# A change to a kernel

A Trainium2 kernel in raw Bass. Each change is traced through the code before it is run; then its result is given, and at the end why.

## The inputs

From the reference program:

~~~python
kernel_name = 'mk_gnn_preln_d4_gnn_r16_37f8c3'
~~~

The reference program's inputs, by name, type and shape:

~~~text
x: float32 [3125, 64]
src: int32 [103125]
dst: int32 [103125]
edge_attr_32: float32 [103125, 32]
edge_attr_64: float32 [103125, 64]
edge_weight: float32 [103125]
edge_weight_n2: float32 [103125]
L0_gnn_W: float32 [64, 64]
L0_gnn_b: float32 [64]
L0_gnn_deg_coeff: float32 [2]
L0_gnn_coeff_param: float32 [3]
L0_gnn_scale_param: float32 [1]
L1_gnn_We: float32 [32, 64]
L1_gnn_be: float32 [64]
L1_gnn_W1: float32 [64, 64]
L1_gnn_b1: float32 [64]
L1_gnn_W2: float32 [64, 64]
L1_gnn_b2: float32 [64]
L1_gnn_eps_gin: float32 []
L1_gnn_gamma: float32 [64]
L1_gnn_beta: float32 [64]
L2_gnn_node_ln_w: float32 [64]
L2_gnn_node_ln_b: float32 [64]
L2_gnn_node_W: float32 [32, 64]
L2_gnn_node_b: float32 [32]
L2_gnn_edge_ln_w: float32 [64]
L2_gnn_edge_ln_b: float32 [64]
L2_gnn_edge_W: float32 [32, 64]
L2_gnn_edge_b: float32 [32]
L2_gnn_red_ln_w: float32 [64]
L2_gnn_red_ln_b: float32 [64]
L2_gnn_red_W: float32 [64, 64]
L2_gnn_red_b: float32 [64]
L3_gnn_W_l: float32 [64, 384]
L3_gnn_W_r: float32 [64, 384]
L3_gnn_att: float32 [6, 64]
L3_gnn_bias: float32 [64]
~~~

## The kernel

This version passes the check below. Parts that the changes do not touch are left out, as marked.

~~~python
import numpy as np
from contextlib import ExitStack, contextmanager
import concourse.bass as bass
from concourse import mybir
F32 = mybir.dt.float32
I32 = mybir.dt.int32
F16 = mybir.dt.float16
BF16 = mybir.dt.bfloat16
ALU = mybir.AluOpType
ACT = mybir.ActivationFunctionType
AX = mybir.AxisListType.X
DVE = mybir.EngineType.DVE
SP = mybir.EngineType.SP
P = 128
N = 3125
E = 103125
D = 64
B = 8
ROWS = B * P
BATCHES = -(-E // (2 * ROWS)) * 2
TILES = BATCHES * B
PAIRS = BATCHES // 2
NB = -(-(N + P) // P)
NPAD = NB * P
# ... lines 25 to 30 left out
H = 6
HP = H // 2
HALF = D // 2
WH = D + 1
ZH = D + 2
FAR = -1.0e30
class Ctx:
# ... lines 38 to 41 left out
    def sb(self, name, shape, dtype=F32):
        return self.stack.enter_context(self.nc.sbuf_tensor(self.phase + name, shape, dtype))
    def ps(self, name, shape, dtype=F32):
        return self.stack.enter_context(self.nc.psum_tensor(self.phase + name, shape, dtype))
    def sem(self, name):
        self.used.append(self.nc.alloc_semaphore(self.phase + name))
        return self.used[-1]
    def sems(self, *names):
        return [self.sem(n) for n in names]
# ... lines 51 to 60 left out
class Chain:
    def __init__(self, engine, sem):
        self.engine, self.sem, self.count = engine, sem, 0
    def __call__(self, ins):
        self.count += 1
        ins.then_inc(self.sem, 1)
        self.engine.wait_ge(self.sem, self.count)
# ... lines 68 to 87 left out
def wait_past(engine, sem, value):
    if not isinstance(value, int) or value > 0:
        engine.wait_ge(sem, value)
def over(ap, n):
    return ap.unsqueeze(2).to_broadcast([ap.shape[0], ap.shape[1], n])
def rows_over(ap, n):
    return ap.unsqueeze(1).to_broadcast([ap.shape[0], n, ap.shape[1]])
def tiles3(ap, a=B):
    return ap.rearrange("p (a b) -> p a b", a=a)
def setup(nc, k, ins):
    with Ctx(nc, "setup_") as c:
# ... lines 99 to 128 left out
        with nc.Block() as block:
# ... lines 130 to 158 left out
            def _(dve):
# ... lines 160 to 199 left out
                step(dve.tensor_scalar(k.eWw[:, :], k.eW[:, :], k.elw[:, :], None, ALU.mult))
                step(dve.tensor_scalar(k.rWw[:, :], k.rW[0:D, :], k.rlw[:, :], None, ALU.mult))
                step(dve.tensor_copy(k.elb_col[:, :], k.elb[:, 0:1].to_broadcast([D, P])))
                step(dve.tensor_copy(k.rlb_col[:, :], k.rlb[:, 0:1].to_broadcast([D, P])))
# ... lines 204 to 211 left out
                step(dve.memset(att[:, :, D], 1.0))
                step(dve.memset(att[:, :, D + 1], -1.0))
        with nc.psum_tensor("fold", [P, 512], F32) as fold, nc.Block() as block:
# ... lines 215 to 221 stand in the diff
                          start=True, stop=True).then_inc(done, 1)
            @block.vector
            def _(dve):
# ... lines 225 to 232 stand in the diff
    return ap.rearrange("p (q b) -> p b q", b=NB)[:, b, :]
class Norm:
# ... lines 235 to 239 left out
    def dve(self, dve, step, out, in_, tmp, relu=False):
# ... lines 241 to 243 left out
        step(dve.scalar_tensor_tensor(out, over(s[:, 0, :], D), -1.0 / D, in_, ALU.mult, ALU.add))
# ... lines 245 to 248 left out
        if relu:
            step(dve.scalar_tensor_tensor(out, out, 0.0, over(s[:, 3, :], D), ALU.max, ALU.mult))
        else:
            step(dve.tensor_tensor(out, out, over(s[:, 3, :], D), ALU.mult))
# ... lines 253 to 257 left out
def transposed(pe, k, ps, src):
    for b in range(NB):
        last = pe.transpose(ps[0:D, b * P:(b + 1) * P], src[:, b, :], k.ident[:, :])
    return last
def node0(nc, k):
    with Ctx(nc, "node0_") as c:
        step_s, hT_ready, hTs_ready, wh_ready, nsq_ready, nrm_ready, row_ready, stored = c.sems(
# ... lines 265 to 268 left out
        ps = c.ps("node_ps", [P, 4096])
# ... lines 270 to 328 left out
def node2(nc, k):
    with Ctx(nc, "node2_") as c:
# ... lines 331 to 336 left out
        ps = c.ps("node_ps", [P, 4096])
        chunks = [(o, min(512, NPAD - o)) for o in range(0, NPAD, 512)]
        with nc.Block() as block:
# ... lines 340 to 379 left out
            def _(dve):
# ... lines 381 to 408 left out
                dve.scalar_tensor_tensor(k.wh[:, :, 0:HALF], k.wh[:, :, 0:HALF], 0.01,
                                         k.wh[:, :, 0:HALF], ALU.mult, ALU.max).then_inc(hn_ready, 1)
# ... lines 411 to 422 left out
            def _(sp):
                sp.wait_ge(hn_ready, 1)
                sp.dma_start(k.t_hn.rearrange("(p b) d -> p b d", p=P),
                             k.wh[:, :, 0:HALF]).then_inc(stored, 16)
# ... lines 427 to 432 left out
        ps = c.ps("node_ps", [P, 8, 512])
# ... lines 434 to 466 left out
def node4(nc, k, out):
    L = 1.0507009873554805
    A = 1.6732632423543772
    with Ctx(nc, "node4_") as c:
        step_s, one_summed, two_summed, oT_ready, copied, o_ready, m_ready, e_ready, x_ready, stored = c.sems(
            "dve_step", "summed_by_gpsimd", "summed_by_vector", "heads_t_in_psum", "heads_t_ready", "heads_in_psum", "negative_part_ready", "exp_ready", "x_ready", "out_stored")
        ps = c.ps("node_ps", [P, 4096])
        half = NPAD // 1024 * 512
        oT = k.accT2[0:D, 0:NPAD]
        def part(acc, j):
            return acc[:, j * NPAD:(j + 1) * NPAD]
        with nc.Block() as block:
# ... lines 479 to 496 left out
            def _(act):
                act.wait_ge(oT_ready, 1)
                act.activation(oT[:, 0:half], ps[0:D, 0:half], ACT.Copy).then_inc(copied, 1)
# ... lines 500 to 502 left out
            def _(dve):
# ... lines 504 to 508 left out
                dve.tensor_copy(oT[:, half:NPAD], ps[0:D, half:NPAD]).then_inc(copied, 1)
# ... lines 510 to 527 left out
class Gather:
    def __init__(self, c, k, table, slot, free):
        self.k, self.table, self.slot, self.free = k, table, slot, free
        self.idx = [c.sb(f"gather_idx{h}", [P, B], I32) for h in (0, 1)]
        self.gate = c.sem("pool_gate")
        self.idx_loaded = [c.sem(f"idx_loaded{h}") for h in (0, 1)]
        self.gathered = [c.sem(f"gathered{h}") for h in (0, 1)]
    def load(self, sp, t, h):
        wait_past(sp, self.gathered[h], B * 16 * t)
        sp.dma_start(self.idx[h][:, :], self.k.src_t[:, bass.ds(t * 2 * B + h * B, B)]
                     ).then_inc(self.idx_loaded[h], 16)
    def gather(self, nc, pool, t, h, kept=None):
        n = 2 * t + h + 1
        pool.wait_ge(self.idx_loaded[h], 16 * (t + 1))
        pool.wait_ge(self.free, n)
        if kept:
            wait_past(pool, kept[h], 16 * t)
        pool.sem_inc(self.gate, 1)
        for j in range(B):
            nc.gpsimd.indirect_dma_start(
                self.slot(h, j), None, self.table[:, :],
                bass.IndirectOffsetOnAxis(ap=self.idx[h][:, j:j + 1], axis=0)).then_inc(self.gathered[h], 16)
    def loop(self, nc, pool, kept=None):
        def body(t, last):
            self.gather(nc, pool, t, 0, kept)
            self.gather(nc, pool, t, 1, kept)
        pairs(pool, body)
def window_starts(nc, k, engine, t, h):
# ... lines 556 to 564 stand in the diff
    with Ctx(nc, "edge0_") as c:
        idx = [c.sb(f"gather_idx{q}", [P, PB], I32) for q in (0, 1)]
        g = [c.sb(f"src_rows{q}", [P, PB, WH]) for q in (0, 1)]
        win = [c.sb(f"window{q}", [P, PB, D]) for q in (0, 1)]
        drow = [c.sb(f"dst_row{h}", [P, ROWS], I32) for h in (0, 1)]
        oht = [c.sb(f"onehot_t{h}", [P, ROWS]) for h in (0, 1)]
# ... lines 571 to 582 left out
        idx_loaded = [c.sem(f"idx_loaded{q}") for q in (0, 1)]
        gathered = [c.sem(f"gathered{q}") for q in (0, 1)]
        rows_loaded = [c.sem(f"rows_loaded{h}") for h in (0, 1)]
        win_loaded = [c.sem(f"window_loaded{q}") for q in (0, 1)]
        (oht_ready, wc_ready, wc_read, norm_ready, hi_ready, lo_ready, oh_ready, oh_used, all_summed,
# ... lines 588 to 595 left out
        gate = c.sem("pool_gate")
        with nc.Block() as block:
            @block.sync
            def _(sp):
                def body(t, q, m):
                    wait_past(sp, gathered[q], 16 * PB * m)
                    sp.dma_start(idx[q][:, :], k.src_t[:, bass.ds(t * PB, PB)]).then_inc(idx_loaded[q], 16)
                    for h in (0, 1):
                        wait_past(sp, oht_ready, 2 * t + h - 1)
# ... lines 605 to 613 left out
            def _(pool):
                nc.gpsimd.memset(k.sums_t[:, NR:NPAD], 0.0)
                def body(t, q, m):
# ... lines 617 to 620 left out
                    for j in range(PB):
                        nc.gpsimd.indirect_dma_start(
                            g[q][:, j, :], None, k.t_wh[:, :],
                            bass.IndirectOffsetOnAxis(ap=idx[q][:, j:j + 1], axis=0)).then_inc(gathered[q], 16)
                by_parity(pool, body)
            @block.tensor
            def _(pe):
                def expand(t, q, m, h):
                    pe.wait_ge(win_loaded[q], 16 * PB * (m + 1))
                    pe.wait_ge(oht_ready, 2 * t + h + 1)
                    wait_past(pe, wc_read, 2 * t + h)
                    for j in range(B):
                        mm = pe.matmul(wc[:, j, :], oht[h][:, j * P:(j + 1) * P], win[q][:, h * B + j, :],
                                       start=True, stop=True)
                    mm.then_inc(wc_ready, 1)
                def add_up(t, q, j):
                    pe.wait_ge(oh_ready, PB * t + j + 1)
                    first = isinstance(t, int) and t == 0 and j == 0
                    for i, (o, w) in enumerate(CHUNKS):
                        mm = pe.matmul(acc[:, i, 0:w], halves[q][:, j, :, :].rearrange("p a d -> p (a d)"),
                                       ring[j % RING][:, o:o + w], start=first, stop=False)
                    mm.then_inc(oh_used, 1)
# ... lines 643 to 655 left out
                for i, (o, w) in enumerate(CHUNKS):
                    mm = pe.matmul(acc[:, i, 0:w], k.nothing[:, :], ring[RING - 1][:, o:o + w],
                                   start=False, stop=True)
                mm.then_inc(all_summed, 1)
            @block.scalar
            def _(act):
# ... lines 662 to 673 left out
                def high(t, q):
                    act.wait_ge(v_done, t + 1)
                    wait_past(act, oh_used, PB * (t - 1))
                    act.activation(halves[q][:, :, 0, :], v[:, :, :], ACT.Copy).then_inc(hi_ready, 1)
# ... lines 678 to 691 left out
                act.activation(k.sums_t[:, 0:1536].rearrange("p (a b) -> p a b", a=3), acc[:, 0:3, :],
                               ACT.Copy).then_inc(copied, 1)
            @block.vector
            def _(dve):
                def spread(t, h):
                    dve.wait_ge(rows_loaded[h], 16 * (t + 1))
                    wait_past(dve, wc_ready, 2 * t + h - 1)
                    dve.tensor_tensor(tiles3(oht[h][:, :]), tiles3(drow[h][:, :]),
                                      over(k.win_node[:, bass.ds(t * PB + h * B, B)], P),
                                      ALU.is_equal).then_inc(oht_ready, 1)
                def one(t, q, j):
                    wait_past(dve, oh_used, PB * t + j + 1 - RING)
                    dve.tensor_scalar(ring[j % RING][:, :], k.node_row[:, :], col[q][:, j:j + 1],
                                      mag[q][:, j:j + 1], ALU.is_equal, ALU.mult).then_inc(oh_ready, 1)
# ... lines 706 to 713 left out
                def both_norms(t, q):
                    dve.tensor_tensor(s[:, 1, :], g[q][:, :, D], nrm[q][:, 1, :], ALU.mult).then_inc(norms_done, 1)
                    wait_past(dve, oh_ready, PB * (t - 1))
                    dve.tensor_copy(col[q][:, :], k.src_f[:, bass.ds(t * PB, PB)]).then_inc(col_done, 1)
# ... lines 718 to 835 left out
def accumulate(nc, dve, k, ps, rows, t, h, n, added):
    for j, base in enumerate(window_starts(nc, k, DVE, t, h)):
        dve.wait_ge(added[j - 2], n if j != 1 else n + 1)
        acc = k.acc[j % 2][0:rows, bass.ds(base, P)]
        dve.tensor_tensor(acc, acc, ps[0:rows, j, :], ALU.add).then_inc(added[j], 1)
def edge1(nc, k):
    with Ctx(nc, "edge1_") as c:
        g = [c.sb(f"src_rows{h}", [P, B, D]) for h in (0, 1)]
        ea = [c.sb(f"edge_attr{h}", [32, ROWS]) for h in (0, 1)]
        oh = [c.sb(f"onehot{h}", [P, B, P]) for h in (0, 1)]
# ... lines 846 to 857 stand in the diff
                def body(t, last):
                    for h in (0, 1):
                        ga.load(sp, t, h)
                        sp.wait_ge(m_ready, 2 * t + h + 1)
                        sp.dma_start(ea[h][:, :], k.ea32[bass.ds(2 * t + h, 1)].rearrange("a f e -> (a f) e")
# ... lines 863 to 865 left out
            def _(pool):
                ga.loop(nc, pool)
            @block.tensor
            def _(pe):
                def messages(n, h, tt):
                    pe.wait_ge(msg_ready, n)
                    pe.wait_ge(ea_ready[h], 16 * tt)
                    pe.wait_ge(ga.gathered[h], B * 16 * tt)
                    pe.matmul(m[h][:, :, :], k.ident[:, :], g[h][:, :, :], start=True, stop=False)
                    for j in range(B):
                        mm = pe.matmul(m[h][:, j, :], ea[h][:, j * P:(j + 1) * P], k.We[:, :],
                                       start=False, stop=(j == B - 1))
                    mm.then_inc(m_ready, 1)
# ... lines 879 to 881 left out
                def body(t, last):
                    for h in (0, 1):
# ... lines 884 to 887 left out
                        pe.wait_ge(oh_ready, n)
                        pe.wait_ge(msg_ready, n + 2)
                        for j in range(B):
                            mm = pe.matmul(sp_[h][:, j, :], msg[h][:, j, :], oh[h][:, j, :],
                                           start=True, stop=True)
                        mm.then_inc(sums_ready, 1)
# ... lines 894 to 905 left out
            def _(dve):
                dve.sem_inc(added[B - 2], 1)
# ... lines 908 to 920 stand in the diff
def edge2(nc, k):
    with Ctx(nc, "edge2_") as c:
        cat = [c.sb(f"cat{h}", [P, B, D]) for h in (0, 1)]
# ... lines 924 to 937 stand in the diff
        (hep_ready, sq1, std1_ready, inv1, he_sc, he_b, cat_ready, catTp_ready, catT_ready, rp_ready,
         sq2, std2_ready, inv2, u_sc, u_b, oh_ready, msg_ready, sums_ready, ones_ready) = c.sems(
            "he_in_psum", "squares1_done", "std1_ready", "inverse1_done", "he_scaled", "he_shifted",
            "cat_ready", "cat_t_in_psum", "cat_t_ready", "msg_in_psum", "squares2_done", "std2_ready",
            "inverse2_done", "msg_scaled", "msg_shifted", "onehot_ready", "msg_ready", "sums_in_psum",
# ... lines 943 to 948 stand in the diff
                def body(t, last):
                    for h in (0, 1):
                        ga.load(sp, t, h)
                        wait_past(sp, hep_ready, 2 * t + h - 1)
                        sp.dma_start(ea[h][:, :], k.ea64[bass.ds(2 * t + h, 1)].rearrange("a f e -> (a f) e")
                                     ).then_inc(ea_ready[h], 16)
                pairs(sp, body)
            @block.gpsimd
            def _(pool):
                ga.loop(nc, pool)
            @block.tensor
            def _(pe):
                def edge_part(h, tt):
                    pe.wait_ge(ea_ready[h], 16 * tt)
                    for j in range(B):
                        mm = pe.matmul(hep[:, j, 0:HALF + D], ea[h][:, j * P:(j + 1) * P], k.eR[:, :],
                                       start=True, stop=True)
                    mm.then_inc(hep_ready, 1)
                def sum_up(n, h):
                    pe.wait_ge(msg_ready, n)
                    pe.wait_ge(oh_ready, n)
                    for j in range(B):
                        mm = pe.matmul(sums[:, j, :], msg[h][:, j, :], oh[h][:, j, :], start=True, stop=True)
                    mm.then_inc(sums_ready, 1)
                pe.sem_inc(catTp_ready, 2)
                edge_part(0, 1)
                pe.wait_ge(ones_ready, 1)
                def body(t, first, last):
                    for h in (0, 1):
# ... lines 978 to 989 stand in the diff
                        pe.wait_ge(catT_ready, n)
# ... lines 991 to 997 stand in the diff
                            if not (first and h == 1):
                                pe.wait_ge(added[B - 1], n)
                            sum_up(n - 1, 1 - h)
                ends_apart(pe, body)
                pe.wait_ge(added[B - 1], BATCHES + 1)
                sum_up(BATCHES, 1)
            @block.scalar
            def _(act):
# ... lines 1006 to 1014 left out
                root(hep[:, :, HALF:HALF + D], 0, 1, sq1, std1_ready)
                def body(t, first, last):
# ... lines 1017 to 1023 stand in the diff
                        act.wait_ge(rp_ready, n)
                        root(rp[:, :, D:2 * D], 1, n, sq2, std2_ready)
                ends_apart(act, body)
            @block.vector
# ... lines 1028 to 1035 stand in the diff
                    dve.wait_ge(inv1, n)
# ... lines 1037 to 1043 stand in the diff
                                             ALU.mult, ALU.max).then_inc(cat_ready, 1)
                def message(n, h):
                    dve.wait_ge(std2_ready, n)
                    dve.reciprocal(st[:, 5, :], st[:, 4, :]).then_inc(inv2, 1)
                    dve.wait_ge(inv2, n)
# ... lines 1049 to 1055 stand in the diff
                                             ALU.mult, ALU.max).then_inc(msg_ready, 1)
                def add(n, h, t):
                    dve.wait_ge(sums_ready, n)
                    accumulate(nc, dve, k, sums, D + 1, t, h, n, added)
                def body(t, first, last):
                    for h in (0, 1):
# ... lines 1062 to 1074 stand in the diff
def edge3a(nc, k):
    with Ctx(nc, "edge3a_") as c:
        g = [c.sb(f"src_rows{h}", [P, B, D]) for h in (0, 1)]
        win = [c.sb(f"window{h}", [P, B, D]) for h in (0, 1)]
        drow = [c.sb(f"dst_row{h}", [P, ROWS], I32) for h in (0, 1)]
        oht = [c.sb(f"onehot_t{h}", [P, ROWS]) for h in (0, 1)]
        hcT = [c.sb(f"both_ends_t{h}", [P, ROWS]) for h in (0, 1)]
        terms = c.sb("terms", [P, B, H * ZH])
        scs = [c.sb(f"scores{h}", [P, H, B]) for h in (0, 1)]
        scT = [c.sb(f"scores_t{h}", [H * B, P]) for h in (0, 1)]
# ... lines 1085 to 1090 stand in the diff
        stored = [c.sem(f"scores_stored{h}") for h in (0, 1)]
# ... lines 1092 to 1097 stand in the diff
            def _(sp):
                def load(t, h):
                    n = 2 * t + h + 1
                    sp.wait_ge(hcTp_ready, n)
                    sp.wait_ge(oht_ready, n)
                    sp.dma_start(drow[h][:, :], k.dst_row[bass.ds(2 * t + h, 1), :].to_broadcast([P, ROWS])
                                 ).then_inc(rows_ready[h], 16)
                    for j, base in enumerate(window_starts(nc, k, SP, t, h)):
                        sp.dma_start(win[h][:, j, :], k.t_h3[bass.ds(base, P), :]
                                     ).then_inc(win_ready[h], 16)
                ga.load(sp, 0, 0)
                ga.load(sp, 0, 1)
                load(0, 0)
                load(0, 1)
                def body(t, last):
                    for h in (0, 1):
                        sp.wait_ge(ga.gathered[h], B * 16 * (t + 1))
                        if not last:
                            ga.load(sp, t + 1, h)
                        sp.dma_start(k.kept[bass.ds(2 * t + h, 1)].rearrange("a p (b d) -> (a p) b d", b=B),
# ... lines 1118 to 1121 left out
                for h in (0, 1):
                    sp.wait_ge(kept[h], 16 * PAIRS)
            @block.gpsimd
            def _(pool):
                ga.loop(nc, pool, kept)
            @block.tensor
            def _(pe):
# ... lines 1129 to 1131 left out
                def turn(n, h, tt):
                    pe.wait_ge(hcT_ready, n)
                    pe.wait_ge(oht_ready, n + 2)
# ... lines 1135 to 1138 left out
                    pe.wait_ge(ga.gathered[h], B * 16 * tt)
                    for j in range(B):
                        cols = slice(j * P, (j + 1) * P)
                        mm = pe.matmul(hcTp[0:D, cols], g[h][:, j, :], k.ident[:, :], start=True, stop=True)
                    mm.then_inc(hcTp_ready, 1)
                def project(n, h, q):
                    pe.wait_ge(terms_ready, 4 * (n - 1) + q + 1)
                    for i in (0, 1):
                        j = 2 * q + i
                        mm = pe.matmul(zp[q % 2][:, i, 0:H * ZH], hcT[h][:, j * P:(j + 1) * P],
                                       k.Wz[:, :], start=True, stop=True)
                    mm.then_inc(z_ready, 1)
# ... lines 1151 to 1171 left out
            def _(act):
                act.sem_inc(hcT_ready, 1)
                act.sem_inc(scT_ready, 1)
                def turned(n, h):
                    act.wait_ge(hcTp_ready, n + 2)
                    act.wait_ge(z_ready, 4 * n)
                    act.activation(hcT[h][:, :], hcTp[:, :], ACT.Copy).then_inc(hcT_ready, 1)
                def store(n, h, at, tt):
                    act.wait_ge(scTp_ready, n + 2)
                    wait_past(act, stored[h], 16 * tt)
                    act.activation(scT[h][:, :], scTp[:, :], ACT.Copy).then_inc(scT_ready, 1)
                    act.wait_ge(scT_ready, n + 1)
                    act.dma_start(k.scores_d[:, bass.ds(at, 1)].rearrange("h a b e -> h (a b) e"),
# ... lines 1185 to 1195 left out
                with act.Fori(2, PAIRS - 1) as t:
                    body(t, False, False)
                body(PAIRS - 1, False, True)
                store(BATCHES, 1, BATCHES - 1, PAIRS - 1)
                for h in (0, 1):
                    act.wait_ge(stored[h], 16 * PAIRS)
            @block.vector
            def _(dve):
# ... lines 1204 to 1214 stand in the diff
                    dve.wait_ge(summed, 2 * n + q // 2 + 1)
                    dve.scalar_tensor_tensor(terms[:, 2 * q:2 * q + 2, :], zp[q % 2][:, :, 0:H * ZH], 0.0,
                                             rows_over(k.att_z[:, :], 2), ALU.max, ALU.mult
                                             ).then_inc(terms_ready, 1)
                def sum_terms(n, h, half):
                    dve.wait_ge(terms_ready, 4 * (n - 1) + 2 * half + 4)
                    dve.wait_ge(scTp_ready, n)
                    j = half * B // 2
# ... lines 1223 to 1234 stand in the diff
                            onehot_t(n + 2, h, t + 1)
                        weigh(n, 2)
# ... lines 1237 to 1239 left out
def softmax(nc, k):
# ... lines 1241 to 1243 left out
    with Ctx(nc, "softmax_") as c:
# ... lines 1245 to 1260 left out
        ps = c.ps("carry_ps", [P, 512])
        with nc.Block() as block:
# ... lines 1263 to 1302 left out
            def _(dve):
                step = Chain(dve, step_s)
                passes = [0]
                def scan(out, data, flags, op0, op1, nothing, back, heads=H, ready=None):
# ... lines 1307 to 1318 left out
                    dve.tensor_copy(edge[:, 1, 0:heads], carry[:, 0:1].to_broadcast([Q, heads])).then_inc(edge_ready, 1)
# ... lines 1320 to 1334 left out
                step(dve.tensor_tensor(loop[:, 0, :], ids[:, 1:TILES + 1], src[:, :], ALU.is_equal))
                scan(times, loop, keep, ALU.mult, ALU.add, 0.0, False, 1)
                step(dve.tensor_scalar(times[:, :, :], times[:, :, :], 1.0, None, ALU.is_equal))
# ... lines 1338 to 1352 left out
def edge3b(nc, k):
    POOL_T, ACT_T = range(0, 5), range(5, 8)
    with Ctx(nc, "edge3b_") as c:
        raw = [c.sb(f"alpha_t{h}", [H * B, P]) for h in (0, 1)]
        al = [c.sb(f"alpha{h}", [P, H, B]) for h in (0, 1)]
        st = [c.sb(f"src_rows{h}", [P, B, D]) for h in (0, 1)]
        hp = [c.sb(f"weighted{h}", [P, B, H, D]) for h in (0, 1)]
# ... lines 1360 to 1365 stand in the diff
            "alpha_in_psum", "alpha_ready", "weighted_by_gpsimd",
            "weighted_by_scalar", "onehot_ready", "accumulator_zeroed")
        summed = [c.sem(f"sums_in_psum{j}") for j in range(B)]
        added = [c.sem(f"added{j}") for j in range(B)]
        starts = [0, 0, 0, 0, 1, 1, 1, 2]
        def weigh(engine, h, tiles):
            a, b = tiles[0], tiles[-1] + 1
            rows = st[h][:, a:b, :].unsqueeze(2).to_broadcast([P, b - a, H, D])
            weights = al[h][:, :, a:b].rearrange("p h b -> p b h").unsqueeze(3).to_broadcast([P, b - a, H, D])
            return engine.tensor_tensor(hp[h][:, a:b, :, :], rows, weights, ALU.mult)
        with nc.Block() as block:
            @block.sync
            def _(sp):
                def body(t, last):
                    for h in (0, 1):
                        n = 2 * t + h + 1
                        at = bass.ds(2 * t + h, 1)
# ... lines 1383 to 1417 left out
            def _(pe):
                pe.sem_inc(alp_ready, 2)
                pe.sem_inc(summed[B - 1], 2)
                def alphas(h, tt):
                    pe.wait_ge(raw_ready[h], 16 * tt)
                    pe.matmul(alp[h][:, :], raw[h][:, :], k.ident[0:H * B, 0:H * B], start=True,
                              stop=True).then_inc(alp_ready, 1)
                alphas(0, 1)
                def body(t, last):
                    for h in (0, 1):
# ... lines 1428 to 1430 left out
                        pe.wait_ge(oh_ready, n)
                        pe.wait_ge(hp_pool, n + 2)
                        for j in range(B):
# ... lines 1434 to 1437 left out
                            for i in range(HP):
                                mm = pe.matmul(sums[j % 4][:, i, :],
                                               hp[h][:, j, 2 * i:2 * i + 2, :].rearrange("p a d -> p (a d)"),
                                               oh[h][:, j, :], start=True, stop=True)
                            mm.then_inc(summed[j], 1)
                pairs(pe, body)
            @block.vector
            def _(dve):
# ... lines 1446 to 1449 left out
                def prepare(n, h, t):
                    dve.wait_ge(alp_ready, n + 2)
# ... lines 1452 to 1458 stand in the diff
                def body(t, last):
                    for h in (0, 1):
# ... lines 1461 to 1463 left out
                        for j, base in enumerate(window_starts(nc, k, DVE, t, h)):
                            dve.wait_ge(summed[j], n + 2 if j == B - 1 else n)
                            dve.wait_ge(added[j - 2], n + starts[j - 2] - (j < 2))
                            acc = acc3[j % 2][:, :, bass.ds(base, P)]
                            dve.tensor_tensor(acc, acc, sums[j % 4][:, :, :], ALU.add).then_inc(added[j], 1)
                pairs(dve, body)
def build(nc, ins, out):
    k = Kept()
    dram = lambda name, shape: nc.dram_tensor(name, shape, F32).ap()
    k.t_wh = dram("table_wh", (NPAD, WH))
    k.t_h = dram("table_h", (NPAD, D))
    k.t_hn = dram("table_hn", (NPAD, HALF))
    k.t_h3 = dram("table_h3", (NPAD, D))
    k.kept = dram("kept_rows", (BATCHES, P, B * D))
    k.scores_d = dram("scores_by_head", (H, BATCHES, B, P))
    k.src_run = ins["src_run"]
    k.src_t, k.dst_row, k.ea32, k.ea64, k.dst_seq = (
        ins["src_t"], ins["dst_row"], ins["ea32"], ins["ea64"], ins["dst_seq"])
    with Ctx(nc) as c:
# ... lines 1483 to 1490 left out
        k.dst_rel = c.sb("dst_rel", [P, TILES])
        k.win_node = c.sb("win_node", [P, TILES])
        k.w_pos = c.sb("w_pos", [P, TILES])
        k.w_neg = c.sb("w_neg", [P, TILES])
        k.ident = c.sb("ident", [P, P])
        k.row0 = c.sb("row0", [P, P])
# ... lines 1497 to 1500 left out
        k.center = c.sb("center", [D, D])
        k.W0 = c.sb("W0", [D + 1, D])
        widths = [2, 3, 1, 1, D, HALF, D, D, D, D, D, D, D, D, H * D]
# ... lines 1504 to 1515 left out
        k.nW = c.sb("nW", [D + 1, HALF])
        k.elw = c.sb("elw", [D, 1])
        k.elb = c.sb("elb", [D, 1])
        k.eW = c.sb("eW", [D, HALF])
# ... lines 1520 to 1522 left out
        k.Wz = c.sb("Wz", [P, H * ZH])
        k.att_z = c.sb("att_z", [P, H * ZH])
        k.Wl_h = c.sb("Wl_h", [P, HP, D])
# ... lines 1526 to 1532 stand in the diff
        k.rlb_col = c.sb("rlb_col", [D, P])
        with Ctx(nc, "layer0_") as layer:
            k.node_row = layer.sb("node_row", [P, NR], F16)
            k.nothing = layer.sb("nothing", [P, P], F16)
# ... lines 1537 to 1556 left out
def kernel(x, src, dst, edge_attr_32, edge_attr_64, edge_weight, edge_weight_n2, L0_gnn_W, L0_gnn_b,
# ... lines 1558 to 1564 left out
    def padded(a, rows, fill=0):
        a = np.asarray(a)
        out = np.full((rows,) + a.shape[1:], fill, a.dtype)
        out[:a.shape[0]] = a
        return out
    def by_tile(a, fill=0):
        return np.ascontiguousarray(padded(a, TILES * P, fill).reshape(TILES, P).T)
    def by_batch_t(a):
        a = padded(a, TILES * P)
        return np.ascontiguousarray(a.reshape(BATCHES, ROWS, a.shape[1]).transpose(0, 2, 1))
    def row(a):
        return np.ascontiguousarray(np.asarray(a).reshape(1, -1))
    def vec(a):
        return np.ascontiguousarray(np.asarray(a).reshape(-1))
    def col(a):
        return np.ascontiguousarray(np.asarray(a).reshape(-1, 1))
    seq = np.full((BATCHES + 1) * ROWS, -2, np.int32)
    seq[0] = -1
    seq[1:1 + BATCHES * ROWS] = padded(dst, TILES * P, N)
    arrays = {
        "x": padded(x, NPAD),
        "src_t": by_tile(src), "dst_t": by_tile(dst, N),
        "src_run": padded(src, TILES * P).reshape(P, TILES),
        "dst_row": padded(dst, TILES * P, N).reshape(BATCHES, ROWS), "dst_seq": seq,
        "w_t": by_tile(edge_weight), "w2_t": by_tile(edge_weight_n2),
        "ea32": by_batch_t(edge_attr_32), "ea64": by_batch_t(edge_attr_64),
        "W0": L0_gnn_W, "b0": row(L0_gnn_b),
        "We": L1_gnn_We, "W1": L1_gnn_W1, "b1": col(L1_gnn_b1),
        "W2": L1_gnn_W2, "b2": row(L1_gnn_b2),
        "nWT": np.asarray(L2_gnn_node_W).T, "nb": row(L2_gnn_node_b),
        "elw": col(L2_gnn_edge_ln_w), "elb": col(L2_gnn_edge_ln_b),
        "eWT": np.asarray(L2_gnn_edge_W).T,
        "rlw": col(L2_gnn_red_ln_w), "rlb": col(L2_gnn_red_ln_b),
        "rWT": np.asarray(L2_gnn_red_W).T, "rb": row(L2_gnn_red_b),
        "Wl": L3_gnn_W_l, "Wr": L3_gnn_W_r,
        "vectors": np.concatenate([vec(v) for v in (
# ... lines 1601 to 1605 left out
    arrays = {f"in_{name}": np.ascontiguousarray(a) for name, a in arrays.items()}
    ins = {name[3:]: nc.dram_tensor(name, a.shape, mybir.dt.from_np(a.dtype), kind="ExternalInput").ap()
# ... lines 1608 to 1611 left out
~~~

## The check

Each version is built for the chip and then run in the instruction-level simulator with its race detector on. The run must end, and the outputs must be finite and agree with the reference within bounds. A version can fail by a data race, a semaphore race, a deadlock, NaN or inf, wrong values, a read of memory that it has not written, or a refusal by the build. The simulator fills memory that was never written with NaN and refuses most reads of bytes that still belong to an earlier tile.

## Change 1, to the kernel above

~~~diff
--- before.py
+++ after.py
@@ -215,7 +215,8 @@
             @block.tensor
             def _(pe):
                 pe.matmul(fold[0:D, 0:HALF], k.center[:, :], k.eWw[:, :], start=True, stop=True)
-                pe.matmul(fold[0:D, 64:64 + D], k.center[:, :], k.rWw[:, :], start=True, stop=True)
+                for o in (0, D):
+                    pe.matmul(fold[o:o + D, 64:64 + D], k.center[:, :], k.rWw[:, :], start=True, stop=True)
                 pe.matmul(fold[:, 128:128 + HALF], k.elb_col[:, :], k.eW[:, :],
                           start=True, stop=True)
                 pe.matmul(fold[:, 192:192 + D], k.rlb_col[:, :], k.rW[0:D, :],
@@ -225,8 +226,9 @@
                 dve.wait_ge(done, 1)
                 dve.tensor_copy(k.eR[:, 0:HALF], fold[0:D, 0:HALF])
                 dve.tensor_copy(k.eR[:, HALF:HALF + D], k.center[:, :])
-                dve.tensor_copy(k.rR[:, 0:D], fold[0:D, 64:64 + D])
-                dve.tensor_copy(k.rR[:, D:2 * D], k.center[:, :])
+                dve.tensor_copy(k.rR[:, 0:D], fold[:, 64:64 + D])
+                dve.tensor_copy(k.rR[0:D, D:2 * D], k.center[:, :])
+                dve.tensor_scalar(k.rR[D:P, D:2 * D], k.ident[D:P, D:P], -1.0 / D, None, ALU.add)
                 dve.tensor_tensor(k.ec[:, :], fold[:, 128:128 + HALF], k.eb[:, :], ALU.add)
                 dve.tensor_tensor(k.rc[:, :], fold[:, 192:192 + D], k.rb[:, :], ALU.add)
 def block_columns(ap, b):
@@ -556,9 +558,11 @@
     return nc.values_load_multi_w_load_instructions(
         k.dst_i[0:1, bass.ds(t * 2 * B + h * B, B)], [engine], min_val=0, max_val=N,
         skip_runtime_bounds_check_because="dst is a node's number, 0 to N - 1, or N in the padding")[1]
-def onehot(dve, k, out, t, h):
-    return dve.tensor_tensor(out, over(k.dst_rel[:, bass.ds(t * 2 * B + h * B, B)], P),
-                             rows_over(k.row0[:, :], B), ALU.is_equal)
+def onehot(dve, k, out, t, h, row):
+    a = row.shape[1]
+    own = k.dst_rel[:, bass.ds(t * 2 * B + h * B, B)].unsqueeze(2).unsqueeze(3)
+    return dve.tensor_tensor(out.rearrange("p b (a w) -> p b a w", a=a), own.to_broadcast([P, B, a, P // a]),
+                             row.unsqueeze(1).to_broadcast([P, B, a, P // a]), ALU.is_equal)
 def edge0(nc, k):
     RING = 8
     CHUNKS = [(o, min(512, NR - o)) for o in range(0, NR, 512)]
@@ -846,12 +850,14 @@
         msg = [c.sb(f"msg{h}", [P, B, D]) for h in (0, 1)]
         m = [c.ps(f"msg_ps{h}", [P, B, D]) for h in (0, 1)]
         sp_ = [c.ps(f"sums_ps{h}", [D, B, P]) for h in (0, 1)]
+        row = c.ps("columns_ps", [P, 1, P])
         ea_ready = [c.sem(f"edge_attr_loaded{h}") for h in (0, 1)]
         oh_ready, m_ready, msg_ready, sums_ready = c.sems(
             "onehot_ready", "msg_in_psum", "msg_ready", "sums_in_psum")
         ga = Gather(c, k, k.t_h, lambda h, j: g[h][:, j, :], m_ready)
         added = [c.sem(f"added{j}") for j in range(B)]
         cleared = c.sem("accumulators_cleared")
+        row_ready = c.sem("columns_in_psum")
         with nc.Block() as block:
             @block.sync
             def _(sp):
@@ -908,13 +914,15 @@
                 dve.sem_inc(added[B - 1], 2)
                 for acc in k.acc:
                     dve.memset(acc, 0.0).then_inc(cleared, 1)
-                onehot(dve, k, oh[0][:, :, :], 0, 0).then_inc(oh_ready, 1)
+                dve.tensor_copy(row[:, 0, :], k.row0[:, :]).then_inc(row_ready, 1)
+                dve.wait_ge(row_ready, 1)
+                onehot(dve, k, oh[0][:, :, :], 0, 0, row[:, :, :]).then_inc(oh_ready, 1)
                 dve.wait_ge(cleared, 2)
                 def body(t, last):
                     for h in (0, 1):
                         n = 2 * t + h + 1
                         if not (last and h):
-                            onehot(dve, k, oh[1 - h][:, :, :], t + h, 1 - h).then_inc(oh_ready, 1)
+                            onehot(dve, k, oh[1 - h][:, :, :], t + h, 1 - h, row[:, :, :]).then_inc(oh_ready, 1)
                         dve.wait_ge(sums_ready, n + 2)
                         accumulate(nc, dve, k, sp_[h], D, t, h, n, added)
                 pairs(dve, body)
@@ -924,14 +932,14 @@
         ea = [c.sb(f"edge_attr{h}", [D, ROWS]) for h in (0, 1)]
         oh = [c.sb(f"onehot{h}", [P, B, P]) for h in (0, 1)]
         msg = [c.sb(f"msg{h}", [P, B, D + 1]) for h in (0, 1)]
-        catT = c.sb("cat_t", [D, ROWS])
+        catT = c.sb("cat_t", [P, 4, P])
         junk = c.sb("squares", [P, 2, B, D])
         st = c.sb("stat", [P, 6, B])
         he = c.sb("he_pre", [P, B, HALF])
         he2 = c.sb("he_pre2", [P, B, HALF])
         u, u2 = c.sb("u", [P, B, D]), c.sb("u2", [P, B, D])
         hep = c.ps("he_ps", [P, B, P])
-        catTp = c.ps("cat_t_ps", [D, ROWS])
+        catTp = c.ps("cat_t_ps", [P, 4, P])
         rp = c.ps("msg_ps", [P, B, P])
         sums = c.ps("sums_ps", [D + 1, B, P])
         ea_ready = [c.sem(f"edge_attr_loaded{h}") for h in (0, 1)]
@@ -943,6 +951,9 @@
             "ones_ready")
         ga = Gather(c, k, k.t_hn, lambda h, j: cat[h][:, j, 0:HALF], catTp_ready)
         added = [c.sem(f"added{j}") for j in range(B)]
+        row_ready = c.sem("columns_in_psum")
+        fixed = c.ps("constants_ps", [P, 512])
+        row, ec, rc = fixed[:, 0:P].unsqueeze(1), fixed[:, P:P + HALF], fixed[:, 2 * P:2 * P + D]
         with nc.Block() as block:
             @block.sync
             def _(sp):
@@ -978,12 +989,9 @@
                         n = 2 * t + h + 1
                         pe.wait_ge(ga.gathered[h], B * 16 * (t + 1))
                         pe.wait_ge(cat_ready, n)
-                        for j in range(B):
-                            if j == 0:
-                                mm = pe.matmul(catTp[:, 0:P], cat[h][:, 0, :], k.ident[:, :],
-                                               start=True, stop=True)
-                            else:
-                                mm = pe.transpose(catTp[:, j * P:(j + 1) * P], cat[h][:, j, :], k.ident[:, :])
+                        for i in range(4):
+                            two = cat[h][:, 2 * i:2 * i + 2, :].rearrange("p a d -> p (a d)")
+                            mm = pe.transpose(catTp[:, i, :], two, k.ident[:, :])
                         mm.then_inc(catTp_ready, 1)
                         if not (last and h):
                             edge_part(1 - h, t + 1 + h)
@@ -991,7 +999,8 @@
                         if not (first and h == 0):
                             pe.wait_ge(u_sc, n - 1)
                         for j in range(B):
-                            mm = pe.matmul(rp[:, j, :], catT[:, j * P:(j + 1) * P], k.rR[:, :],
+                            o = j % 2 * D
+                            mm = pe.matmul(rp[:, j, :], catT[o:o + D, j // 2, :], k.rR[o:o + D, :],
                                            start=True, stop=True)
                         mm.then_inc(rp_ready, 1)
                         if not (first and h == 0):
@@ -1017,7 +1026,7 @@
                     for h in (0, 1):
                         n = 2 * t + h + 1
                         act.wait_ge(catTp_ready, n + 2)
-                        act.activation(catT[:, :], catTp[:, :], ACT.Copy).then_inc(catT_ready, 1)
+                        act.activation(catT[:, :, :], catTp[:, :, :], ACT.Copy).then_inc(catT_ready, 1)
                         if not (last and h):
                             act.wait_ge(hep_ready, n + 1)
                             root(hep[:, :, HALF:HALF + D], 0, n + 1, sq1, std1_ready)
@@ -1028,8 +1037,12 @@
             def _(dve):
                 dve.sem_inc(added[B - 2], 1)
                 dve.sem_inc(added[B - 1], 2)
+                dve.tensor_copy(fixed[:, 0:P], k.row0[:, :]).then_inc(row_ready, 1)
+                dve.tensor_copy(ec, k.ec[:, :]).then_inc(row_ready, 1)
+                dve.tensor_copy(rc, k.rc[:, :]).then_inc(row_ready, 1)
                 dve.memset(msg[0][:, :, D], 1.0)
                 dve.memset(msg[1][:, :, D], 1.0).then_inc(ones_ready, 1)
+                dve.wait_ge(row_ready, 3)
                 def edge_row(n, h):
                     dve.wait_ge(std1_ready, n)
                     dve.reciprocal(st[:, 2, :], st[:, 1, :]).then_inc(inv1, 1)
@@ -1037,7 +1050,7 @@
                     dve.tensor_tensor(he[:, :, :], hep[:, :, 0:HALF], over(st[:, 2, :], HALF),
                                       ALU.mult).then_inc(he_sc, 1)
                     dve.wait_ge(he_sc, n)
-                    dve.tensor_tensor(he2[:, :, :], he[:, :, :], rows_over(k.ec[:, :], B),
+                    dve.tensor_tensor(he2[:, :, :], he[:, :, :], rows_over(ec, B),
                                       ALU.add).then_inc(he_b, 1)
                     dve.wait_ge(he_b, n)
                     dve.scalar_tensor_tensor(cat[h][:, :, HALF:D], he2[:, :, :], 0.01, he2[:, :, :],
@@ -1049,7 +1062,7 @@
                     dve.tensor_tensor(u[:, :, :], rp[:, :, 0:D], over(st[:, 5, :], D),
                                       ALU.mult).then_inc(u_sc, 1)
                     dve.wait_ge(u_sc, n)
-                    dve.tensor_tensor(u2[:, :, :], u[:, :, :], rows_over(k.rc[:, :], B),
+                    dve.tensor_tensor(u2[:, :, :], u[:, :, :], rows_over(rc, B),
                                       ALU.add).then_inc(u_b, 1)
                     dve.wait_ge(u_b, n)
                     dve.scalar_tensor_tensor(msg[h][:, :, 0:D], u2[:, :, :], 0.01, u2[:, :, :],
@@ -1062,13 +1075,13 @@
                         n = 2 * t + h + 1
                         edge_row(n, h)
                         if not (first and h == 0):
-                            onehot(dve, k, oh[1 - h][:, :, :], t - 1 + h, 1 - h).then_inc(oh_ready, 1)
+                            onehot(dve, k, oh[1 - h][:, :, :], t - 1 + h, 1 - h, row).then_inc(oh_ready, 1)
                         if not first:
                             add(n - 2, h, t - 1)
                         if not (first and h == 0):
                             message(n - 1, 1 - h)
                 ends_apart(dve, body)
-                onehot(dve, k, oh[1][:, :, :], PAIRS - 1, 1).then_inc(oh_ready, 1)
+                onehot(dve, k, oh[1][:, :, :], PAIRS - 1, 1, row).then_inc(oh_ready, 1)
                 add(BATCHES - 1, 0, PAIRS - 1)
                 message(BATCHES, 1)
                 add(BATCHES, 1, PAIRS - 1)
@@ -1085,6 +1098,7 @@
         hcTp = c.ps("both_ends_t_ps", [P, ROWS])
         zp = [c.ps(f"z_ps{b}", [P, 2, 512]) for b in (0, 1)]
         scTp = c.ps("scores_t_ps", [H * B, P])
+        nums = c.ps("window_nodes_ps", [P, 2, B])
         rows_ready = [c.sem(f"rows_loaded{h}") for h in (0, 1)]
         win_ready = [c.sem(f"window_loaded{h}") for h in (0, 1)]
         kept = [c.sem(f"rows_kept{h}") for h in (0, 1)]
@@ -1092,6 +1106,7 @@
         oht_ready, hcTp_ready, hcT_ready, z_ready, terms_ready, summed, scTp_ready, scT_ready = c.sems(
             "onehot_ready", "both_ends_t_in_psum", "both_ends_t_ready", "z_in_psum", "terms_ready",
             "terms_summed", "scores_t_in_psum", "scores_t_ready")
+        nums_ready = c.sem("window_nodes_in_psum")
         ga = Gather(c, k, k.t_h3, lambda h, j: g[h][:, j, :], hcTp_ready)
         with nc.Block() as block:
             @block.sync
@@ -1204,11 +1219,16 @@
                 dve.sem_inc(oht_ready, 2)
                 dve.sem_inc(terms_ready, 2)
                 dve.sem_inc(summed, 4)
+                def nodes(n, h, t):
+                    dve.wait_ge(oht_ready, n)
+                    dve.tensor_copy(nums[:, h, :], k.win_node[:, bass.ds(t * 2 * B + h * B, B)]
+                                    ).then_inc(nums_ready, 1)
                 def onehot_t(n, h, t):
+                    dve.wait_ge(nums_ready, n)
                     dve.wait_ge(hcTp_ready, n)
                     dve.wait_ge(rows_ready[h], 16 * (t + 1))
                     dve.tensor_tensor(tiles3(oht[h][:, :]), tiles3(drow[h][:, :]),
-                                      over(k.win_node[:, bass.ds(t * 2 * B + h * B, B)], P),
+                                      over(nums[:, h, :], P),
                                       ALU.is_equal).then_inc(oht_ready, 1)
                 def weigh(n, q):
                     dve.wait_ge(z_ready, 4 * (n - 1) + q + 9)
@@ -1223,12 +1243,16 @@
                     dve.tensor_reduce(scs[h][:, :, j:j + B // 2].rearrange("p h b -> p b h"),
                                       terms[:, j:j + B // 2, :].rearrange("p b (h f) -> p b h f", h=H),
                                       AX, ALU.add).then_inc(summed, 1)
+                nodes(1, 0, 0)
+                nodes(2, 1, 0)
                 onehot_t(1, 0, 0)
                 onehot_t(2, 1, 0)
                 def body(t, last):
                     for h in (0, 1):
                         n = 2 * t + h + 1
                         weigh(n, 0)
+                        if not last:
+                            nodes(n + 2, h, t + 1)
                         weigh(n, 1)
                         sum_terms(n, h, 0)
                         if not last:
@@ -1360,6 +1384,8 @@
         oh = [c.sb(f"onehot{h}", [P, B, P]) for h in (0, 1)]
         alp = [c.ps(f"alpha_ps{h}", [P, H * B]) for h in (0, 1)]
         sums = [c.ps(f"sums_ps{i}", [P, HP, P]) for i in range(4)]
+        row = c.ps("columns_ps", [P, 1, P])
+        row_ready = c.sem("columns_in_psum")
         raw_ready = [c.sem(f"alpha_loaded{h}") for h in (0, 1)]
         st_ready = [c.sem(f"rows_loaded{h}") for h in (0, 1)]
         alp_ready, al_ready, hp_pool, hp_act, oh_ready, zeroed = c.sems(
@@ -1452,7 +1478,9 @@
                     dve.wait_ge(hp_pool, n)
                     dve.wait_ge(hp_act, n)
                     dve.tensor_copy(al[h][:, :, :].rearrange("p h b -> p (h b)"), alp[h][:, :]).then_inc(al_ready, 1)
-                    onehot(dve, k, oh[h][:, :, :], t, h).then_inc(oh_ready, 1)
+                    onehot(dve, k, oh[h][:, :, :], t, h, row[:, :, :]).then_inc(oh_ready, 1)
+                dve.tensor_copy(row[:, 0, :], k.row0[:, :]).then_inc(row_ready, 1)
+                dve.wait_ge(row_ready, 1)
                 prepare(1, 0, 0)
                 dve.memset(k.accT[:, :], 0.0).then_inc(zeroed, 1)
                 dve.wait_ge(zeroed, 1)
@@ -1526,7 +1554,7 @@
         k.eWw = c.sb("eWw", [D, HALF])
         k.rWw = c.sb("rWw", [D, D])
         k.eR = c.sb("eR", [D, HALF + D])
-        k.rR = c.sb("rR", [D, 2 * D])
+        k.rR = c.sb("rR", [P, 2 * D])
         k.ec = c.sb("ec", [P, HALF])
         k.rc = c.sb("rc", [P, D])
         k.elb_col = c.sb("elb_col", [D, P])
~~~

### Trace

1. Hunks in order.
- setup PE: the `rWw` fold is written to `fold[0:64]` and `fold[64:128]`, columns 64:128. Setup DVE: `k.rR` is filled on 128 partitions.
- `onehot` takes a `row` operand and becomes 4-D.
- edge1: PSUM `row`, semaphore `row_ready`, one copy, one wait.
- edge2: `catT` and `catTp` become [128,4,128]. New PSUM `fixed` [128,512] holds `row`, `ec`, `rc`. Four paired transposes. The `rp` matmuls take operands from partition `o = j % 2 * D`. The ACT copy is 3-D. DVE reads `ec`, `rc`, `row` from PSUM.
- edge3a: PSUM `nums` [128,2,8], semaphore `nums_ready`, new `nodes`.
- edge3b: PSUM `row`, `row_ready`.
- build: `k.rR` becomes [128,128].

2. Setup PE. Do the two fold matmuls collide? Both take `k.center` and `k.rWw` from partition 0, so they share row tile 0 and differ in column tile, with outputs on partitions 0-63 and 64-127. These are disjoint quadrants of one bank. Each matmul has `start=True, stop=True`, so clearing written-bits loses no sum. Matmuls complete in program order, and `done` sits on the last one, so `dve.wait_ge(done, 1)` covers the added matmul.

3. Setup DVE. `fold[:, 64:128]` is now written on all 128 partitions, and shape [128,64] matches `k.rR[:, 0:D]`. The lower right block is `k.ident[64:128,64:128] - 1/64`, which is I − 1/D on partitions 64-127, with input and output starting at the same partition. The lines that fill `k.center` and `k.ident` are left out. The four regions of `k.rR` are disjoint and together cover it.

4. `onehot`. With `row` of shape [128,1,128], `a = 1`, and out, `own` and `row` are all [128,8,1,128]. One input is in PSUM and one in SBUF, which the limit of one PSUM tensor input allows. In edge2, `fixed[:, 0:P].unsqueeze(1)` has the same shape.

5. PSUM banks, counting each tensor up to whole 2 KiB banks.
- edge1: `m` 2×1, `sp_` 2×2 (4096 B each), `row` 1, total 7.
- edge2: `hep` 2, `catTp` 1 (4×128×4 = 2048 B), `rp` 2, `sums` 2, `fixed` 1, total 8.
- edge3a: `hcTp` 2, `zp` 2×2, `scTp` 1, `nums` 1, total 8.
- edge3b: `alp` 2, `sums` 4 (1536 B each), `row` 1, total 7.
All fit in 8. How the allocator places tensors smaller than a bank (`nums` beside `scTp`, `row` in edge3b) is not printed.

6. edge1 and edge3b `row`. The copy carries `then_inc(row_ready, 1)` and `dve.wait_ge(row_ready, 1)` stands before the first `onehot`. Only DVE touches `row`, and it is written once. In edge1 the later `dve.wait_ge(cleared, 2)` is unchanged.

7. edge2 `fixed`. The three copies go to columns 0:128, 128:160 and 256:320, each incrementing `row_ready`. `dve.wait_ge(row_ready, 3)` can only be met by all three, and it precedes `edge_row`. `he + ec` and `u + rc` each have a single PSUM input. Only DVE uses that bank.

8. edge2 transposes. `cat[h][:, 2i:2i+2, :]` is 128 contiguous columns, so `two` is [128,128]. In `catTp[:, i, :]`, partitions 0-63 hold tile 2i and 64-127 hold tile 2i+1. All four use the whole array and write fp32 into one bank without accumulating. ACT copies after `act.wait_ge(catTp_ready, n + 2)`: pre-increment 2 plus n, so 3 at n=1. PE overwrites `catTp` in trip n+1 after its own `pe.wait_ge(catT_ready, n)` in trip n. ACT overwrites `catT` in trip n+1 after the transposes of n+1, which complete after the `rp` matmuls of n by program order on PE. The removed j==0 matmul carried no wait.

9. edge2 `rp` indexing. j=0 uses o=0 and `catT[0:64,0]`, tile 0. j=1 uses o=64 and `catT[64:128,0]`, tile 1. j=7 uses `catT[64:128,3]`, tile 7. Both operands start at the same partition o, and `k.rR[64:128]` repeats the top half by steps 2 and 3. The arithmetic is that of the old code.

10. Which banks do those matmuls write? `rp` is [128,8,128] fp32, 512 B per j, so j=0..3 fall in its first bank and j=4..7 in its second. Each output spans all 128 partitions, so all four quadrants. The contraction is now 64 rows at partition 0 for even j and at partition 64 for odd j. The Trainium skill, "TensorE: Matmul & The Clock Gate", says the operands' start partition fixes the row tile, and matmuls on distinct row groups run concurrently, starting a few nanoseconds apart. So j=0 (row tile 0) and j=1 (row tile 64) write one bank at once.

11. Does anything separate them? The loop `for j in range(B)` has no wait inside, and `mm.then_inc(rp_ready, 1)` hangs only on j=7. The waits on `catT_ready` and `u_sc` precede the loop. In-order completion does not prevent overlap. The Trainium skill, "PSUM — Partial Sum Buffer", says different row tiles may not access one bank at the same time, that software must synchronise them, and that two such writes into one bank × quadrant raise the collision error. Disjoint columns do not help. Before the change every j used row tile 0. The neighbouring pairs (0,1), (1,2), (2,3), (4,5), (5,6), (6,7) conflict on every trip, from n=1.

12. edge3a `nums`, with `oht_ready` pre-incremented by 2, so `onehot_t(m)` leaves m+2.
- Read after write: `nodes(n)` is the n-th increment of `nums_ready`. The prologue gives 1 and 2, then trip n gives n+2. `onehot_t(n+2)` waits `nums_ready >= n+2`, which is its own slot's copy.
- Write after read: `nodes(n+2, h)` waits `oht_ready >= n+2`, reached when `onehot_t(n)`, the last reader of slot h, completes. At n=1 this is 3.
- Prologue: waits for 1 and 2 are met by the pre-increment, and both slots are fresh.
- End: BATCHES = 102 and PAIRS = 51. The last `nodes` is at t=49, h=1, reading columns 50×16+8 = 808 to 816 = TILES. Both `nodes` and `onehot_t` are skipped when `last`.
Every wait names an earlier DVE instruction, so no cycle arises.

13. Weighing. The semaphore counts close, the banks fit and the indices are right. The remaining fault is step 11: alternating row tiles writing the same bank of `rp` with no semaphore between them. It follows from the printed lines alone and arises on the first trip of edge2 on every schedule. A shared bank for the small PSUM tensors in edge3a or edge3b would come later and would be the same kind of fault. The forecast is a PSUM bank conflict reported in edge2.

Verdict before the run: it fails with a data race (chance of passing: 27 in 100).

### Result

The version failed with a data race.

~~~text
PsumBankConflict: PSUM bank conflict (core 0): PE WRITE(edge2_msg_ps) and the earlier PE WRITE(edge2_msg_ps) both use PSUM bank 3, partitions 0-31, and nothing orders them: the earlier instruction is PE instruction #8536 and engine PE is only synchronized with PE instructions through #8527. PSUM collision: two Tensor Engine matmuls from different row tiles (stationary operands at SBUF partitions 0 and 64, tiling mode 64x128) write the same PSUM bank quadrant (partitions 0-127 and 0-127) without ordering. The PE array runs different row tiles of one tiling mode concurrently; on trn2 this is NRT error 1004 (PSUM_COLLISION) at 4 or more fp32 columns per matmul and silently wrong sums at 1-2 columns.
Prior Instruction I-5368 :  PE Matmult wait:S[edge2_cat_t_ready]>=1 out=[dt.float32@edge2_msg_ps_set:[[1024, 128], [1, 128]]] in=[dt.float32@rR_set:[[128, 64], [1, 128]], dt.float32@edge2_cat_t_set:[[512, 64], [1, 128]]] start_tensor_calc=True stop_tensor_calc=True tile_size=(64, 128) tile_position=(0, 0) 
Current Instruction I-5369 :  PE Matmult out=[dt.float32@edge2_msg_ps_set+128:[[1024, 128], [1, 128]]] in=[dt.float32@rR_set+8192:[[128, 64], [1, 128]], dt.float32@edge2_cat_t_set+32768:[[512, 64], [1, 128]]] start_tensor_calc=True stop_tensor_calc=True tile_size=(64, 128) tile_position=(64, 0) 
~~~

## Trying a fix

Steps 10 and 11 found this. I-5368 and I-5369 are j=0 and j=1, from SBUF partitions 0 and 64, both in bank 3 of edge2_msg_ps. Each row tile needs its own bank: even j takes slots 0-3, odd j slots 4-7, and `sum_up` must select the same slots.

~~~diff
--- before.py
+++ after.py
@@ -980,5 +980,6 @@
                     pe.wait_ge(oh_ready, n)
                     for j in range(B):
-                        mm = pe.matmul(sums[:, j, :], msg[h][:, j, :], oh[h][:, j, :], start=True, stop=True)
+                        mm = pe.matmul(sums[:, j, :], msg[h][:, j % 2 * 4 + j // 2, :], oh[h][:, j, :],
+                                       start=True, stop=True)
                     mm.then_inc(sums_ready, 1)
                 pe.sem_inc(catTp_ready, 2)
@@ -1001,5 +1002,5 @@
                         for j in range(B):
                             o = j % 2 * D
-                            mm = pe.matmul(rp[:, j, :], catT[o:o + D, j // 2, :], k.rR[o:o + D, :],
+                            mm = pe.matmul(rp[:, j % 2 * 4 + j // 2, :], catT[o:o + D, j // 2, :], k.rR[o:o + D, :],
                                            start=True, stop=True)
                         mm.then_inc(rp_ready, 1)
~~~

Slots 0-3 fill one bank from row tile 0 and slots 4-7 the other from row tile 64. The printed DVE operations treat the eight slots alike, and column D of `msg` is 1.0 in all, so only `sum_up` needs the mapping; the left-out `root` likely works per slot too. Semaphore counts and space stay as they were. The main risk is a hidden fault in edge3a, where `nums` would collide if it shared a bank with `scTp`. Chance of passing: 80 in 100.

The patched version passed the check.

The run bears out the slot mapping: it passes with the two row tiles in separate banks, so the patch cures the fault, though it was not run on a chip. It adds no wait, keeps the paired transposes and gives up nothing of the change; slot order in `rp` and `msg` now differs from tile order. That `root` works per slot was a guess at left-out lines, which the pass supports.

## Why change 1 failed

The rule is in the Trainium skill, "PSUM — Partial Sum Buffer": matmuls from different row tiles of one tiling mode may not write one bank × quadrant at the same time, and software has to keep them apart. Before the change every j took its operands from partition 0, so one row tile wrote `rp`, in program order.

A chip would be harmed: by that page, matmuls of 128 columns from two row tiles into one bank × quadrant raise error 1004.

The trace in hindsight. Steps 10 and 11 decided it: 512 B per j puts j=0..3 in one bank, `o` alternates between row tiles 0 and 64, and the loop holds no wait.

Step 3 rested on left-out lines for `k.center` and `k.ident`; the pass of the patched version, with that fill unchanged, supports the reading. Step 5 left the placement of tensors smaller than a bank open, and step 13 a possible later conflict. The patched version keeps `nums` and `row` as they were and ran through edge3a and edge3b with no conflict reported, so none arises in the check; on a chip, not run.

To carry over. When a change makes matmuls with no wait between them take their operands from different row tiles (here start partitions 0 and 64), work out the PSUM bank of each output from its byte offset. Row tiles of one tiling mode that write the same quadrants each need their own bank, or a wait or an explicit drain between them; disjoint columns and program order are not enough.
